# A change to a kernel

A Trainium2 kernel in raw Bass. Each change is traced through the code before it is run; then its result is given, and at the end why.

## The inputs

From the reference program:

~~~python
kernel_name = 'mk_flamingo_gated_d1_seqx_r8_ed53b6'
~~~

The reference program's inputs, by name, type and shape:

~~~text
x: float32 [32, 64, 256]
ctx_2048: float32 [32, 64, 256]
mask_BxS2_bk0: bool [32, 64]
g_xattn: float32 [1]
g_ffn: float32 [1]
L0_ffn_gate_w: float32 [16, 256]
L0_ffn_w1: float32 [16, 352, 256]
L0_ffn_w2: float32 [16, 256, 176]
L0_ffn_shared_w1: float32 [704, 256]
L0_ffn_shared_w2: float32 [256, 352]
~~~

## The kernel

This version passes the check below. Parts that the changes do not touch are left out, as marked.

~~~python
from contextlib import ExitStack
import concourse.bass as bass
from concourse import mybir
B, S, M, D = 32, 64, 64, 256
P = 128
N = B * S
T = N // P
BT = P // S
KC = D // P
G = 4
NGRP = T // G
GT = G * P
E, I, TOPK = 16, 176, 6
IC = 2
IR = I // IC
SI = 352
SC = -(-SI // P)
W1C = KC * 2 * I
ROW = D + E
U = 4
SLOT_TILES = (TOPK * N + E * (P - 1)) // P
ST = -(-SLOT_TILES // U) * U
EPS = 1e-5
MASKED = -1e30 * D ** 0.5
AHEAD = 3
C_IDENT, C_IOTA, C_TRI, C_K128, C_ID1, C_PAD, C_END = 0, 128, 256, 384, 400, 416, 417
HOT = 4
def srows(c):
    return min(P, SI - c * P)
def sparse_block(nc, x, ctx_n, ctx_t, mask, gates, gate_w, w1, w1s, w2, w2s, consts, sel, out):
    f32, f32r, f16 = mybir.dt.float32, mybir.dt.float32r, mybir.dt.float16
    u8, i32, u32 = mybir.dt.uint8, mybir.dt.int32, mybir.dt.uint32
    ALU, ACT, AX = mybir.AluOpType, mybir.ActivationFunctionType, mybir.AxisListType
    rows_dram = nc.dram_tensor("rows_dram", (N + P, ROW), f32, kind="Internal").ap()
    sums = [nc.dram_tensor(f"sum_{k}", (N + P, D), f32, kind="Internal").ap() for k in "xy"]
    with ExitStack() as stack:
        def sem(name):
            return stack.enter_context(nc.semaphore(name))
        def allocator(s):
            return lambda name, shape, dt=f32: s.enter_context(nc.sbuf_tensor(name, shape, dt))
# ... lines 41 to 44 left out
        rows = sb("rows", [P, G, ROW])
# ... lines 46 to 62 left out
        RAWC = max(W1C, SC * D)
        raw = sb("raw", [P, 4, RAWC])
# ... lines 65 to 83 left out
        act_s = sb("act_s", [P, 2, GT])
        hsh, hsl = sb("hsh", [P, SC, GT], f32r), sb("hsl", [P, SC, GT], f32r)
        zero = sb("zero", [P, ROW])
        first.close()
        HOT_BYTES = 2 * HOT * TOPK * (P + 2 * ST)
# ... lines 89 to 91 left out
        hot_tile01 = sb("hot_tile01", [P, HOT, TOPK, ST], f16)
# ... lines 93 to 106 left out
        bank = stack.enter_context(nc.psum_tensor("bank", [P, 8, 512], f32))
        xnT_ps = bank[:, 0:2, :].rearrange("p b (t c n) -> p (b t) c n", t=2, c=KC)
        read_ps = bank[:, 0:2, :].rearrange("p b (t n) -> p (b t) n", t=2)
        score_ps = bank[:, 2, :].rearrange("p (t n) -> p t n", t=G)
        x2T_ps = bank[:, 3, :].rearrange("p (t c n) -> p t c n", t=2, c=KC)
        logit_ps = bank[:, 3, 0:G * E].rearrange("p (t e) -> p t e", t=G)
        outs_ps = bank[:, 3, :].rearrange("p (t n) -> p t n", t=2)
        gate_ps, up_ps = [bank[:, 4, :], bank[:, 6, :]], [bank[:, 5, :], bank[:, 7, :]]
# ... lines 115 to 119 left out
        consts_in, x_arrived, ctx_arrived = sem("consts_in"), sem("x_arrived"), sem("ctx_arrived")
# ... lines 121 to 127 left out
        high_made, low_made = sem("high_made"), sem("low_made")
        gather_ids_made, scatter_ids_made = sem("gather_ids_made"), sem("scatter_ids_made")
        dma_allowed = sem("dma_allowed")
        high2_made, low2_made = sem("high2_made"), sem("low2_made")
        moments_made, rstd_made = sem("moments_made"), sem("rstd_made")
        xn_made, xnT_done, xnT_made = sem("xn_made"), sem("xnT_done"), sem("xnT_made")
        scored, max_made, exp_made = sem("scored"), sem("max_made"), sem("exp_made")
        probsT_done, probsT_made, readout_done = sem("probsT_done"), sem("probsT_made"), sem("readout_done")
        x2n_made = sem("x2n_made")
        x2T_done, xTh_made, xTl_made = sem("x2T_done"), sem("xTh_made"), sem("xTl_made")
        logits_done, logits_shifted, route_exp, weights_made = (
            sem("logits_done"), sem("logits_shifted"), sem("route_exp"), sem("weights_made"))
        s_up_done, s_tanh_made, s_act_made, s_high_made, s_low_made = (
            sem("s_up_done"), sem("s_tanh_made"), sem("s_act_made"), sem("s_high_made"), sem("s_low_made"))
        s_down_done, s_out_made = sem("s_down_done"), sem("s_out_made")
        ranked, places_made = sem("ranked"), sem("places_made")
        hot_made, hot_scaled, hot_used = (
            sem("hot_made"), sem("hot_scaled"), sem("hot_used"))
# ... lines 146 to 158 left out
        identity = const[:, C_IDENT:C_IDENT + P]
        def wait(eng, s, value):
            if not (isinstance(value, int) and value <= 0):
                eng.wait_ge(s, value)
        def groups(eng, body):
            body(0)
            with eng.Fori(1, NGRP - 1) as n:
                body(n)
        def slot_tiles(eng, step, turn=None):
            turn = turn or (lambda i: None)
            for i in range(2):
                experts = turn(i)
                for k in range(U):
                    step(i * U + k, k, i, experts)
            with eng.Fori(2, ST // U - 1) as i:
                experts = turn(i)
                for k in range(U):
                    step(i * U + k, k, i, experts)
            experts = turn(ST // U - 1)
            for j in range(ST - U, ST + AHEAD):
                step(j, j % U, j // U, experts)
        turns_made = [0]
        def turn_experts(eng, i, before):
            first = i - before
            turns_made[0] += 1
            regs = [eng.alloc_register(f"expert_{turns_made[0]}_{q}") for q in range((1 + before) * U)]
            eng.load(regs, tile_expert[0:1, bass.ds(first * U, len(regs))])
            return {q - before * U: bass.RuntimeValue.of_register_unchecked(reg, min_val=0, max_val=E - 1)
                    for q, reg in enumerate(regs)}
        def high2(act, q):
            act.wait_ge(raw2_in[q % 2], 16 * (q // 2 + 1))
            nc.scalar.copy(W2h[:, 2 * q:2 * q + 2, :, :].rearrange("p e c n -> p (e c n)"),
                           raw2[:, q % 2, :, :].rearrange("p e n -> p (e n)")).then_inc(high2_made, 1)
        @block.sync
        def _(sp):
            def load_x(g):
                wait(sp, moments_made, 2 * g - 1)
                wait(sp, x2_stored, (g - 1) * 16)
                sp.dma_start(x_in[:, g % 2, :, :],
                             x[bass.ds(g * GT, GT), :].rearrange("(t p) d -> p t d", p=P)).then_inc(x_arrived, 16)
            def load_ctx(g):
                wait(sp, moments_made, 2 * g)
                sp.dma_start(ctxT_in[:, :, :, :], ctx_t[:, bass.ds(g * G, G), :, :]).then_inc(ctx_arrived, 16)
                sp.dma_start(ctx_in[:, :, :], ctx_n[bass.ds(g * GT, GT), :].rearrange("(t p) d -> p t d", p=P)
                             ).then_inc(ctx_arrived, 16)
            def load_piece(k, src, cols, made):
                wait(sp, low_made, made)
                sp.dma_start(raw[:, k, 0:cols], src).then_inc(raw_in[k], 16)
            def store_x2(g):
                sp.wait_ge(moments_made, 2 * g + 2)
                sp.dma_start(sums[0][bass.ds(g * GT, GT), :].rearrange("(t p) d -> p t d", p=P),
                             x_in[:, g % 2, :, :]).then_inc(x2_stored, 16)
            def store_rows(g):
                sp.wait_ge(weights_made, g + 1)
                sp.dma_start(rows_dram[bass.ds(g * GT, GT), :].rearrange("(t p) d -> p t d", p=P),
                             rows[:, :, :]).then_inc(rows_stored, 16)
            def store_shared(g, h):
                sp.wait_ge(s_out_made, 2 * g + h + 1)
                sp.dma_start(sums[1][bass.ds(g * GT + h * 2 * P, 2 * P), :].rearrange("(t p) d -> p t d", p=P),
                             y[:, 2 * h:2 * h + 2, :]).then_inc(shared_stored[h], 16)
            load_x(0)
            for dst, src in ((const[:, :], consts), (mask_words[:, :, :], mask), (selector[:, :], sel),
                             (gates_in[:, :], gates), (raw_gate[:, :, :], gate_w)):
                sp.dma_start(dst, src).then_inc(consts_in, 16)
            load_ctx(0)
            load_piece(0, w1s[:, 0, :], 2 * SI, 0)
            load_piece(1, w1s[:, 1, :], 2 * SI, 0)
            load_piece(2, w2s[:, :], SC * D, 0)
            load_x(1)
            for k in range(4):
                load_piece((3 + k) % 4, w1[k, :, :], W1C, k)
            sp.wait_ge(zero_made, 1)
# ... lines 231 to 233 left out
            store_x2(0)
            load_ctx(1)
            def body(n):
                store_rows(n)
                for k in range(4):
                    sp.wait_ge(low_made, n * 4 + 4 + k)
                    sp.dma_start(raw[:, (3 + k) % 4, 0:W1C], w1[n * 4 + 4 + k, :, :]).then_inc(raw_in[(3 + k) % 4], 16)
                    if k == 1 and n + 2 < NGRP:
                        load_x(n + 2)
                store_shared(n, 0)
                store_x2(n + 1)
                if n + 2 < NGRP:
                    load_ctx(n + 2)
                store_shared(n, 1)
            for n in range(NGRP - 1):
                body(n)
            store_rows(3)
            store_shared(3, 0)
            store_shared(3, 1)
            sp.wait_ge(s_down_done, 2 * NGRP)
            for q in range(E // 2):
                if q >= 2:
# ... lines 256 to 271 left out
            sp.dma_start(out[(NGRP - 1) * GT:, :].rearrange("(t p) d -> p t d", p=P),
                         part[:, (NGRP - 1) % 2, 0, :, :]).then_inc(out_stored, 16)
            sp.wait_ge(out_stored, 16 * NGRP)
        @block.tensor
        def _(pe):
            def split_product(dst, lh, ll, rh, rl, start, stop):
                nc.tensor.matmul(dst, lh, rh, start=start, stop=False)
                nc.tensor.matmul(dst, lh, rl, start=False, stop=False)
                return nc.tensor.matmul(dst, ll, rh, start=False, stop=stop)
            def transpose_xn(g):
                pe.wait_ge(xn_made, g + 1)
                for t in range(G):
                    for c in range(KC):
                        end = nc.tensor.transpose(xnT_ps[:, t, c, :], xn[:, t, c * P:(c + 1) * P], identity)
                end.then_inc(xnT_done, 1)
            def scores(g):
                pe.wait_ge(ctx_arrived, g * 32 + 32)
                pe.wait_ge(xnT_made, g + 1)
                for t in range(G):
                    nc.tensor.matmul(score_ps[:, t, :], selector_r[:, :],
                                     bias[:, bass.ds(g * G + t, 1), :].rearrange("b t m -> b (t m)"),
                                     start=True, stop=False)
                    for c in range(KC):
                        end = nc.tensor.matmul(score_ps[:, t, :], xnT[:, t, c, :], ctxT_in[:, t, c, :],
                                               start=False, stop=c == KC - 1)
                end.then_inc(scored, 1)
            def transpose_probs(g):
                pe.wait_ge(exp_made, g + 1)
                for t in range(G):
                    end = nc.tensor.transpose(score_ps[:, t, :], probs[:, t, :], identity)
                end.then_inc(probsT_done, 1)
            def readout(g):
                pe.wait_ge(probsT_made, g + 1)
                for t in range(G):
                    end = nc.tensor.matmul(read_ps[:, t, :], probsT[:, t, :], ctx_in[:, t, :], start=True, stop=True)
                end.then_inc(readout_done, 1)
            def transpose_x2n(g, h):
                if h == 0:
                    pe.wait_ge(x2n_made, g + 1)
                    wait(pe, s_out_made, 2 * g)
                else:
                    pe.wait_ge(xTl_made, 2 * g + 1)
                for t in range(2):
                    for c in range(KC):
                        end = nc.tensor.transpose(x2T_ps[:, t, c, :], rows[:, 2 * h + t, c * P:(c + 1) * P], identity)
                end.then_inc(x2T_done, 1)
            def logits(g):
                pe.wait_ge(xTl_made, 2 * g + 2)
                for t in range(G):
                    n = 0
                    for a in (xTh, xTl):
                        for b in (Gh, Gl):
                            for c in range(KC):
                                end = nc.tensor.matmul(logit_ps[:, t, :], a[:, c * GT + t * P:c * GT + (t + 1) * P],
                                                       b[:, c, :], start=n == 0, stop=n == 7)
                                n += 1
                end.then_inc(logits_done, 1)
            def shared_up(g, c):
                pe.wait_ge(xTl_made, 2 * g + 2)
                wait(pe, s_act_made, 3 * g + c - 1)
                r = srows(c)
                for dst, at in ((gate_ps[c % 2], 0), (up_ps[c % 2], SI)):
                    for k in range(KC):
                        a = slice(at + c * P, at + c * P + r)
                        tok = slice(k * GT, (k + 1) * GT)
                        end = split_product(dst[0:r, :], W1sh[:, k, a], W1sl[:, k, a], xTh[:, tok], xTl[:, tok],
                                            k == 0, k == KC - 1)
                end.then_inc(s_up_done, 1)
            def shared_down(g, h):
                pe.wait_ge(s_low_made, 3 * g + 3)
                if h == 0:
                    pe.wait_ge(route_exp, g + 1)
                else:
                    pe.wait_ge(s_out_made, 2 * g + 1)
                for t in range(2):
                    for c in range(SC):
                        r, tok = srows(c), slice((2 * h + t) * P, (2 * h + t + 1) * P)
                        end = split_product(outs_ps[:, t, :], hsh[0:r, c, tok], hsl[0:r, c, tok],
                                            W2sh[0:r, c, :], W2sl[0:r, c, :], c == 0, c == SC - 1)
                end.then_inc(s_down_done, 1)
            pe.wait_ge(consts_in, 16 * 5)
            pe.wait_ge(valid_reduced, 1)
            nc.tensor.matmul(valid_ps, selector[:, :], any_valid[:, :], start=True, stop=True).then_inc(valid_spread, 1)
            transpose_xn(0)
            pe.wait_ge(bias_made, 1)
            pe.wait_ge(gate_parts, 2)
            scores(0)
            transpose_probs(0)
            readout(0)
            pe.wait_ge(valid_made, 1)
            pe.wait_ge(low_made, 3)
            def body(n):
                transpose_x2n(n, 0)
                transpose_x2n(n, 1)
                shared_up(n, 0)
                logits(n)
                transpose_xn(n + 1)
                shared_up(n, 1)
                scores(n + 1)
                shared_up(n, 2)
                transpose_probs(n + 1)
                shared_down(n, 0)
                readout(n + 1)
                shared_down(n, 1)
            groups(pe, body)
            n = NGRP - 1
# ... lines 378 to 382 left out
            pe.wait_ge(routing_consts, 1)
            pe.wait_ge(weights_made, NGRP)
            nc.tensor.matmul(bank[:, 0, 0:(T + 1) * E], ones[:, :], zeros16[:, :], start=True, stop=False)
            nc.tensor.matmul(bank[:, 0, 0:T * E], tri[:, :], chosen[:, :, :].rearrange("p t e -> p (t e)"),
# ... lines 387 to 405 left out
                def transpose_rows(j1, k1, i1):
                    pe.wait_ge(gathered[k1], i1 * 16 + 16)
                    wait(pe, c_xTl_made, j1 - 1)
                    for c in range(KC):
                        end = nc.tensor.transpose(gT_ps[:, k1 % 2, c * P:(c + 1) * P],
                                                  rows[:, k1, c * P:(c + 1) * P], identity)
                    end.then_inc(c_xT_done, 1)
# ... lines 413 to 453 left out
        def _(act):
            def copy_xnT(g):
                act.wait_ge(xnT_done, g + 1)
                nc.scalar.copy(xnT[:, :, :, :].rearrange("p t c n -> p (t c n)"),
                               bank[:, 0:2, :].rearrange("p b n -> p (b n)")).then_inc(xnT_made, 1)
            def exp_scores(g):
                act.wait_ge(max_made, g + 1)
                for t in range(G):
                    end = nc.scalar.activation(probs[:, t, :], score_ps[:, t, :], ACT.Exp, bias=small[:, 1, t:t + 1],
                                               scale=D ** -0.5, accum_out=small[:, 2, t:t + 1])
                end.then_inc(exp_made, 1)
            def copy_probsT(g):
                act.wait_ge(probsT_done, g + 1)
                nc.scalar.copy(probsT[:, :, :].rearrange("p t n -> p (t n)"), bank[:, 2, :]).then_inc(probsT_made, 1)
            def high_x2n(g, h):
                act.wait_ge(x2T_done, 2 * g + h + 1)
                nc.scalar.copy(xTh[:, :].rearrange("p (c t n) -> p t c n", c=KC, t=G)[:, 2 * h:2 * h + 2, :, :],
                               x2T_ps).then_inc(xTh_made, 1)
            def exp_logits(g):
                act.wait_ge(logits_shifted, g + 1)
                nc.scalar.activation(router[:, 0, :, :], router[:, 1, :, :], ACT.Exp).then_inc(route_exp, 1)
            def shared_tanh(g, c):
                act.wait_ge(s_up_done, 3 * g + c + 1)
                wait(act, s_low_made, 3 * g + c - (1 if c else 0))
                r = srows(c)
                nc.scalar.activation(act_s[0:r, c % 2, :], gate_ps[c % 2][0:r, :], ACT.Tanh, scale=0.5
                                     ).then_inc(s_tanh_made, 1)
            def shared_high(g, c):
                act.wait_ge(s_act_made, 3 * g + c + 1)
                if c == 0:
                    wait(act, s_down_done, 2 * g)
                r = srows(c)
                nc.scalar.copy(hsh[0:r, c, :], act_s[0:r, c % 2, :]).then_inc(s_high_made, 1)
            def shared_out(g, h):
                act.wait_ge(s_down_done, 2 * g + h + 1)
                wait(act, shared_stored[h], g * 16)
                nc.scalar.copy(y[:, 2 * h:2 * h + 2, :], outs_ps).then_inc(s_out_made, 1)
            def high(k, dst, cols, value):
                act.wait_ge(raw_in[k], value)
                nc.scalar.copy(dst, raw[:, k, 0:cols]).then_inc(high_made, 1)
            def high_expert(e, k, value):
                high(k, W1h[:, bass.ds(e, 1), :, :].rearrange("p e c n -> p (e c n)"), W1C, value)
# ... lines 496 to 501 left out
            high(1, W1sh[:, 1, :], 2 * SI, 16)
            exp_scores(0)
            copy_probsT(0)
            high(2, W2sh[:, :, :].rearrange("p c n -> p (c n)"), SC * D, 16)
            for k in range(4):
                high_expert(k, (3 + k) % 4, 16 if k == 0 else 32)
            def body(n):
                def expert(k):
                    high_expert(n * 4 + 4 + k, (3 + k) % 4, n * 16 + (32 if k == 0 else 48))
                high_x2n(n, 0)
                high_x2n(n, 1)
                shared_tanh(n, 0)
                shared_high(n, 0)
                copy_xnT(n + 1)
                exp_logits(n)
                expert(0)
                shared_tanh(n, 1)
                shared_high(n, 1)
                exp_scores(n + 1)
                expert(1)
                shared_tanh(n, 2)
                shared_high(n, 2)
                copy_probsT(n + 1)
                expert(2)
                shared_out(n, 0)
                expert(3)
                shared_out(n, 1)
            groups(act, body)
            n = NGRP - 1
# ... lines 531 to 551 left out
            def step(j, k, i, experts):
                static = isinstance(j, int)
                def high_rows(j1, k1):
                    act.wait_ge(c_xT_done, j1 + 1)
                    nc.scalar.copy(xTh[:, (k1 % 2) * 2 * P:(k1 % 2 + 1) * 2 * P], gT_ps[:, k1 % 2, 0:2 * P]
                                   ).then_inc(c_xTh_made, 1)
# ... lines 558 to 569 left out
                if (not static) or 2 <= j <= ST + 1:
# ... lines 571 to 573 left out
                    nc.scalar.copy(y[:, k2, :], y_ps[:, k2 % 2, 0:D]).then_inc(c_y_made, 1)
            act.wait_ge(shared_stored[0], 16 * NGRP)
            act.wait_ge(shared_stored[1], 16 * NGRP)
            slot_tiles(act, step)
        @block.vector
        def _(dve):
            def chained(ins, value):
                ins.then_inc(vector_step, 1)
                dve.wait_ge(vector_step, value)
            def chain_over():
                dve.sem_clear(vector_step)
            def x_tile(g, t):
                return x_in[:, bass.ds(g % 2, 1), t, :].rearrange("p g d -> p (g d)")
            def moments_of(k, g):
                first = 2 if k else 1
                for t in range(G):
                    end = nc.vector.bn_stats(stats[:, k, t, :],
                                             x_tile(g, t))
                chained(end, first)
                for t in range(G):
                    end = nc.vector.bn_aggr(moments[:, k, t, :], stats[:, k, t, :])
                end.then_inc(moments_made, 1)
                chain_over()
            def norm(g, k, dst):
                dve.wait_ge(rstd_made, 2 * g + k + 1)
                for t in range(G):
                    end = nc.vector.tensor_scalar(dst[:, t, 0:D],
                                                  x_tile(g, t),
                                                  moments[:, k, t, 0:1], newton[:, k, 7, t:t + 1],
                                                  ALU.subtract, ALU.mult)
                return end
            def norm_x(g):
                norm(g, 0, xn).then_inc(xn_made, 1)
            def score_max(g):
                dve.wait_ge(scored, g + 1)
                chained(nc.vector.tensor_reduce(out=small[:, 0, :], in_=score_ps, axis=AX.X, op=ALU.max), 1)
                nc.vector.tensor_scalar(small[:, 1, :], small[:, 0, :], -(D ** -0.5), None, ALU.mult
                                        ).then_inc(max_made, 1)
                chain_over()
            def attend(g):
                dve.wait_ge(exp_made, g + 1)
                chained(nc.vector.reciprocal(small[:, 3, :], small[:, 2, :]), 1)
                chained(nc.vector.tensor_tensor(small[:, 4, :], small[:, 3, :], valid_gate[:, bass.ds(g * G, G)],
                                                ALU.mult), 2)
                chain_over()
                dve.wait_ge(readout_done, g + 1)
                for t in range(G):
                    xt = x_tile(g, t)
                    end = nc.vector.scalar_tensor_tensor(out=xt, in0=read_ps[:, t, :], scalar=small[:, 4, t:t + 1],
                                                         in1=xt, op0=ALU.mult, op1=ALU.add)
                chained(end, 1)
                moments_of(1, g)
            def norm_x2(g):
                wait(dve, rows_stored, g * 16)
                norm(g, 1, rows).then_inc(x2n_made, 1)
            def low_x2n(g, h):
                dve.wait_ge(xTh_made, 2 * g + h + 1)
                view = [a.rearrange("p (c t n) -> p t c n", c=KC, t=G)[:, 2 * h:2 * h + 2, :, :]
                        for a in (xTl[:, :], xTh[:, :].bitcast(f32))]
                for t in range(2):
                    end = nc.vector.tensor_tensor(view[0][:, t, :, :], x2T_ps[:, t, :, :], view[1][:, t, :, :],
                                                  ALU.subtract)
                end.then_inc(xTl_made, 1)
            def route(g):
                dve.wait_ge(logits_done, g + 1)
                chained(nc.vector.tensor_reduce(out=rsmall[:, 0, :], in_=logit_ps, axis=AX.X, op=ALU.max), 1)
                nc.vector.tensor_tensor(router[:, 1, :, :], logit_ps,
                                        rsmall[:, 0, :].unsqueeze(2).to_broadcast([P, G, E]), ALU.subtract
                                        ).then_inc(logits_shifted, 1)
                dve.wait_ge(route_exp, g + 1)
                chained(nc.vector.tensor_reduce(out=rsmall[:, 1, :], in_=router[:, 0, :, :], axis=AX.X, op=ALU.add), 2)
                chained(nc.vector.reciprocal(rsmall[:, 2, :], rsmall[:, 1, :]), 3)
                chained(nc.vector.tensor_tensor(router[:, 1, :, :], router[:, 0, :, :],
                                                rsmall[:, 2, :].unsqueeze(2).to_broadcast([P, G, E]), ALU.mult), 4)
                for t in range(G):
                    end = nc.vector.max(out=top8[:, t, :], in_=router[:, 1, t, :])
                chained(end, 5)
                chained(nc.vector.memset(top8[:, :, TOPK:8], -1.0), 6)
                for t in range(G):
                    end = nc.vector.match_replace(out=router[:, 2, t, :], in_to_replace=top8[:, t, :],
                                                  in_values=router[:, 1, t, :], imm_value=-1.0)
                chained(end, 7)
                now = chosen[:, bass.ds(g * G, G), :]
                chained(nc.vector.tensor_scalar(now, router[:, 2, :, :], 0.0, None, ALU.is_lt), 8)
                nc.vector.scalar_tensor_tensor(out=rows[:, :, D:ROW], in0=router[:, 1, :, :], scalar=half_tanh[:, :],
                                               in1=now, op0=ALU.mult, op1=ALU.mult).then_inc(weights_made, 1)
                chain_over()
            def shared_act(g, c):
                r = srows(c)
                a = act_s[0:r, c % 2, :]
                dve.wait_ge(s_tanh_made, 3 * g + c + 1)
                chained(nc.vector.scalar_tensor_tensor(out=a, in0=a, scalar=1.0, in1=gate_ps[c % 2][0:r, :],
                                                       op0=ALU.add, op1=ALU.mult), 1)
                nc.vector.scalar_tensor_tensor(out=a, in0=a, scalar=half_tanh[0:r, :], in1=up_ps[c % 2][0:r, :],
                                               op0=ALU.mult, op1=ALU.mult).then_inc(s_act_made, 1)
                chain_over()
            def one_hots(t):
                if t >= HOT:
                    dve.wait_ge(hot_used, t - HOT + 1)
                for of, number, width in ((hot_slot, slot_no, P), (hot_tile01, tile_no, ST)):
                    end = nc.vector.tensor_tensor(of[:, t % HOT, :, :],
                                                  iota[:, 0:width].unsqueeze(1).to_broadcast([P, TOPK, width]),
                                                  number[:, t, 0:TOPK].unsqueeze(2).to_broadcast([P, TOPK, width]),
                                                  ALU.is_equal)
                end.then_inc(hot_made, 1)
# ... lines 679 to 691 left out
            nc.vector.tensor_scalar(valid_gate[:, :], valid_ps, gate_tanh[:, 0:1], None, ALU.mult
                                    ).then_inc(valid_made, 1)
            norm_x(0)
            score_max(0)
            nc.vector.tensor_copy(iota[:, :], const[:, C_IOTA:C_IOTA + P])
            nc.vector.tensor_copy(tri[:, :], const[:, C_TRI:C_TRI + P])
            nc.vector.memset(ones[:, :], 1.0)
            nc.vector.memset(prefix[:, :, :], 0.0)
            nc.vector.memset(zeros16[:, :], 0.0).then_inc(routing_consts, 1)
            attend(0)
            norm_x2(0)
            def body(n):
                low_x2n(n, 0)
                dve.wait_ge(x_arrived, n * 16 + 32)
                low_x2n(n, 1)
                moments_of(0, n + 1)
                shared_act(n, 0)
                norm_x(n + 1)
                route(n)
                shared_act(n, 1)
                score_max(n + 1)
                shared_act(n, 2)
                attend(n + 1)
                norm_x2(n + 1)
            groups(dve, body)
            n = NGRP - 1
            low_x2n(n, 0)
            low_x2n(n, 1)
            shared_act(n, 0)
            route(n)
            shared_act(n, 1)
            dve.wait_ge(ranked, 1)
            over = wide[:, 0, :].rearrange("p (e k) -> p e k", e=E)
            chained(nc.vector.tensor_tensor(over, rank_ps[:, T, :].unsqueeze(2).to_broadcast([P, E, T]),
                                            const[:, C_K128:C_K128 + T].unsqueeze(1).to_broadcast([P, E, T]),
# ... lines 727 to 754 left out
                                  ).then_inc(places_made, 1)
            chain_over()
            shared_act(n, 2)
            dve.wait_ge(places_made, 1)
            for t in range(T):
                one_hots(t)
            dve.wait_ge(hot_used, T)
            chained(nc.vector.tensor_scalar(wide[:, 0, 0:ST], inverse_ps, 0.0, const[:, C_PAD:C_PAD + 1],
# ... lines 763 to 770 left out
                def low_rows(j1, k1):
                    dve.wait_ge(c_xTh_made, j1 + 1)
                    at = slice((k1 % 2) * 2 * P, (k1 % 2 + 1) * 2 * P)
                    nc.vector.tensor_tensor(xTl[:, at], gT_ps[:, k1 % 2, 0:2 * P], xTh[:, at].bitcast(f32),
                                            ALU.subtract).then_inc(c_xTl_made, 1)
                def ids(ring, j1, k1, made):
                    nc.vector.tensor_copy(ring[:, k1:k1 + 1], slot_ids[:, bass.ds(j1, 1)]).then_inc(made, 1)
# ... lines 778 to 811 left out
        def _(pool):
            def rstd(g, k):
                n = newton[:, k, :, :]
                step = [0]
                def chained(ins):
                    step[0] += 1
                    ins.then_inc(pool_step, 1)
                    pool.wait_ge(pool_step, step[0])
                pool.wait_ge(moments_made, 2 * g + k + 1)
                chained(nc.gpsimd.tensor_tensor(n[:, 0, :], moments[:, k, :, 1], eps[:, :], ALU.add))
                nc.gpsimd.tensor_scalar(n[:, 1, :], n[:, 0, :], -0.5, None, ALU.mult)
                chained(nc.gpsimd.tensor_scalar(n[:, 2, :].bitcast(i32), n[:, 0, :].bitcast(i32), -0.5,
                                                float(0x5f3759df), ALU.mult, ALU.add))
                for src, dst in ((2, 5), (5, 6), (6, 7)):
                    chained(nc.gpsimd.tensor_tensor(n[:, 3, :], n[:, src, :], n[:, src, :], ALU.mult))
                    chained(nc.gpsimd.tensor_tensor(n[:, 4, :], n[:, 3, :], n[:, 1, :], ALU.mult))
                    chained(nc.gpsimd.tensor_scalar(n[:, 3, :], n[:, 4, :], 1.5, None, ALU.add))
                    end = nc.gpsimd.tensor_tensor(n[:, dst, :], n[:, 3, :], n[:, src, :], ALU.mult)
                    if dst < 7:
                        chained(end)
                end.then_inc(rstd_made, 1)
                pool.sem_clear(pool_step)
            def low(dst, k, high, cols, value):
                pool.wait_ge(high_made, value)
                nc.gpsimd.tensor_tensor(dst, raw[:, k, 0:cols], high, ALU.subtract).then_inc(low_made, 1)
            def low_expert(e, k, value):
                low(W1l[:, bass.ds(e, 1), :, :].rearrange("p e c n -> p (e c n)"), k,
                    W1h[:, bass.ds(e, 1), :, :].bitcast(f32).rearrange("p e c n -> p (e c n)"), W1C, value)
            def shared_low(g, c):
                pool.wait_ge(s_high_made, 3 * g + c + 1)
                r = srows(c)
                nc.gpsimd.tensor_tensor(hsl[0:r, c, :], act_s[0:r, c % 2, :], hsh[0:r, c, :].bitcast(f32),
                                        ALU.subtract).then_inc(s_low_made, 1)
            nc.gpsimd.memset(eps[:, :], EPS).then_inc(pool_step, 1)
            pool.wait_ge(pool_step, 1)
            pool.sem_clear(pool_step)
            rstd(0, 0)
            for k in range(2):
                low(W1sl[:, k, :], k, W1sh[:, k, :].bitcast(f32), 2 * SI, k + 1)
            rstd(0, 1)
            low(W2sl[:, :, :].rearrange("p c n -> p (c n)"), 2, W2sh[:, :, :].bitcast(f32).rearrange("p c n -> p (c n)"),
                SC * D, 3)
            for k in range(4):
                low_expert(k, (3 + k) % 4, 4 + k)
            def body(n):
                def expert(k):
                    low_expert(n * 4 + 4 + k, (3 + k) % 4, n * 4 + 8 + k)
                rstd(n + 1, 0)
                shared_low(n, 0)
                expert(0)
                shared_low(n, 1)
                expert(1)
                shared_low(n, 2)
                expert(2)
                rstd(n + 1, 1)
                expert(3)
            groups(pool, body)
            for c in range(SC):
                shared_low(NGRP - 1, c)
            for q in range(E // 2):
                pool.wait_ge(high2_made, q + 1)
                at = slice(2 * q, 2 * q + 2)
                nc.gpsimd.tensor_tensor(W2l[:, at, :, :].rearrange("p e c n -> p (e c n)"),
                                        raw2[:, q % 2, :, :].rearrange("p e n -> p (e n)"),
                                        W2h[:, at, :, :].bitcast(f32).rearrange("p e c n -> p (e c n)"),
                                        ALU.subtract).then_inc(low2_made, 1)
            def no_wait_in_dma():
                pool.sem_inc(dma_allowed, 1)
            def gather(j, k):
                pool.wait_ge(gather_ids_made, j + 1)
                no_wait_in_dma()
                nc.gpsimd.indirect_dma_start(
                    out=rows[:, k, :], out_offset=None, in_=rows_dram,
                    in_offset=bass.IndirectOffsetOnAxis(ap=gather_ids[:, k:k + 1], axis=0),
                    bounds_check=N + P - 1).then_inc(gathered[k], 16)
# ... lines 887 to 911 left out
def kernel(x, ctx_2048, mask_BxS2_bk0, g_xattn, g_ffn, L0_ffn_gate_w, L0_ffn_w1, L0_ffn_w2,
# ... lines 913 to 943 left out
    args = {k: nc.dram_tensor("in_" + k, a.shape, mybir.dt.from_np(a.dtype), kind="ExternalInput").ap()
            for k, a in arrays.items()}
    out = nc.dram_tensor("out", (N, D), mybir.dt.float32, kind="ExternalOutput").ap()
# ... lines 947 to 950 left out
~~~

## The check

Each version is built for the chip and then run in the instruction-level simulator with its race detector on. The run must end, and the outputs must be finite and agree with the reference within bounds. A version can fail by a data race, a semaphore race, a deadlock, NaN or inf, wrong values, a read of memory that it has not written, or a refusal by the build. The simulator fills memory that was never written with NaN and refuses most reads of bytes that still belong to an earlier tile. The race detector takes semaphore waits and drains, with what follows from them, as order. Queue order serves between TensorE's matmuls and transposes, except in the row-tile case below; on another engine it does not order a compute instruction's write after an earlier compute instruction's read, whatever the distance. It also counts as data races, when nothing orders them, two engines on one PSUM bank and 32-partition quadrant, reads included; two matmuls from different row tiles of one tiling mode into one bank and quadrant; and two Pool instructions in which different Q7 cores both read or both write the same 16 partitions, the cores being counted from each operand's start partition. A wait on an engine's compute instruction covers its earlier compute instructions. Most reads of SBUF or PSUM bytes last written under another tensor's name are refused, padding included.

## Change 1, to the kernel above

~~~diff
--- before.py
+++ after.py
@@ -108,7 +108,7 @@
         xnT_ps = bank[:, 0:2, :].rearrange("p b (t c n) -> p (b t) c n", t=2, c=KC)
         read_ps = bank[:, 0:2, :].rearrange("p b (t n) -> p (b t) n", t=2)
         score_ps = bank[:, 2, :].rearrange("p (t n) -> p t n", t=G)
-        x2T_ps = bank[:, 3, :].rearrange("p (t c n) -> p t c n", t=2, c=KC)
+        x2T_ps = [bank[:, b, :].rearrange("p (t c n) -> p t c n", t=2, c=KC) for b in (3, 6)]
         logit_ps = bank[:, 3, 0:G * E].rearrange("p (t e) -> p t e", t=G)
         outs_ps = bank[:, 3, :].rearrange("p (t n) -> p t n", t=2)
         gate_ps, up_ps = [bank[:, 4, :], bank[:, 6, :]], [bank[:, 5, :], bank[:, 7, :]]
@@ -129,7 +129,8 @@
         gather_ids_made, scatter_ids_made = sem("gather_ids_made"), sem("scatter_ids_made")
         dma_allowed = sem("dma_allowed")
         high2_made, low2_made = sem("high2_made"), sem("low2_made")
-        moments_made, rstd_made = sem("moments_made"), sem("rstd_made")
+        moments_made = [sem("moments_made"), sem("moments2_made")]
+        rstd_made = [sem("rstd_made"), sem("rstd2_made")]
         xn_made, xnT_done, xnT_made = sem("xn_made"), sem("xnT_done"), sem("xnT_made")
         scored, max_made, exp_made = sem("scored"), sem("max_made"), sem("exp_made")
         probsT_done, probsT_made, readout_done = sem("probsT_done"), sem("probsT_made"), sem("readout_done")
@@ -162,8 +163,9 @@
                 eng.wait_ge(s, value)
         def groups(eng, body):
             body(0)
-            with eng.Fori(1, NGRP - 1) as n:
+            with eng.Fori(1, NGRP - 2) as n:
                 body(n)
+            body(NGRP - 2, front=False)
         def slot_tiles(eng, step, turn=None):
             turn = turn or (lambda i: None)
             for i in range(2):
@@ -192,12 +194,13 @@
         @block.sync
         def _(sp):
             def load_x(g):
-                wait(sp, moments_made, 2 * g - 1)
+                wait(sp, moments_made[0], g)
                 wait(sp, x2_stored, (g - 1) * 16)
+                wait(sp, x2n_made, g - 1)
                 sp.dma_start(x_in[:, g % 2, :, :],
                              x[bass.ds(g * GT, GT), :].rearrange("(t p) d -> p t d", p=P)).then_inc(x_arrived, 16)
             def load_ctx(g):
-                wait(sp, moments_made, 2 * g)
+                wait(sp, moments_made[1], g)
                 sp.dma_start(ctxT_in[:, :, :, :], ctx_t[:, bass.ds(g * G, G), :, :]).then_inc(ctx_arrived, 16)
                 sp.dma_start(ctx_in[:, :, :], ctx_n[bass.ds(g * GT, GT), :].rearrange("(t p) d -> p t d", p=P)
                              ).then_inc(ctx_arrived, 16)
@@ -205,7 +208,7 @@
                 wait(sp, low_made, made)
                 sp.dma_start(raw[:, k, 0:cols], src).then_inc(raw_in[k], 16)
             def store_x2(g):
-                sp.wait_ge(moments_made, 2 * g + 2)
+                sp.wait_ge(moments_made[1], g + 1)
                 sp.dma_start(sums[0][bass.ds(g * GT, GT), :].rearrange("(t p) d -> p t d", p=P),
                              x_in[:, g % 2, :, :]).then_inc(x2_stored, 16)
             def store_rows(g):
@@ -221,10 +224,10 @@
                              (gates_in[:, :], gates), (raw_gate[:, :, :], gate_w)):
                 sp.dma_start(dst, src).then_inc(consts_in, 16)
             load_ctx(0)
+            load_x(1)
             load_piece(0, w1s[:, 0, :], 2 * SI, 0)
             load_piece(1, w1s[:, 1, :], 2 * SI, 0)
             load_piece(2, w2s[:, :], SC * D, 0)
-            load_x(1)
             for k in range(4):
                 load_piece((3 + k) % 4, w1[k, :, :], W1C, k)
             sp.wait_ge(zero_made, 1)
@@ -234,16 +237,16 @@
             store_x2(0)
             load_ctx(1)
             def body(n):
-                store_rows(n)
+                if n + 2 < NGRP:
+                    load_x(n + 2)
                 for k in range(4):
                     sp.wait_ge(low_made, n * 4 + 4 + k)
                     sp.dma_start(raw[:, (3 + k) % 4, 0:W1C], w1[n * 4 + 4 + k, :, :]).then_inc(raw_in[(3 + k) % 4], 16)
-                    if k == 1 and n + 2 < NGRP:
-                        load_x(n + 2)
-                store_shared(n, 0)
+                store_rows(n)
                 store_x2(n + 1)
                 if n + 2 < NGRP:
                     load_ctx(n + 2)
+                store_shared(n, 0)
                 store_shared(n, 1)
             for n in range(NGRP - 1):
                 body(n)
@@ -280,6 +283,7 @@
                 return nc.tensor.matmul(dst, ll, rh, start=False, stop=stop)
             def transpose_xn(g):
                 pe.wait_ge(xn_made, g + 1)
+                wait(pe, moments_made[1], g)
                 for t in range(G):
                     for c in range(KC):
                         end = nc.tensor.transpose(xnT_ps[:, t, c, :], xn[:, t, c * P:(c + 1) * P], identity)
@@ -310,10 +314,10 @@
                     pe.wait_ge(x2n_made, g + 1)
                     wait(pe, s_out_made, 2 * g)
                 else:
-                    pe.wait_ge(xTl_made, 2 * g + 1)
+                    wait(pe, s_act_made, 3 * g - 1)
                 for t in range(2):
                     for c in range(KC):
-                        end = nc.tensor.transpose(x2T_ps[:, t, c, :], rows[:, 2 * h + t, c * P:(c + 1) * P], identity)
+                        end = nc.tensor.transpose(x2T_ps[h][:, t, c, :], rows[:, 2 * h + t, c * P:(c + 1) * P], identity)
                 end.then_inc(x2T_done, 1)
             def logits(g):
                 pe.wait_ge(xTl_made, 2 * g + 2)
@@ -326,17 +330,18 @@
                                                        b[:, c, :], start=n == 0, stop=n == 7)
                                 n += 1
                 end.then_inc(logits_done, 1)
-            def shared_up(g, c):
+            def shared_up(g, c, parts=(0, 1)):
                 pe.wait_ge(xTl_made, 2 * g + 2)
                 wait(pe, s_act_made, 3 * g + c - 1)
                 r = srows(c)
-                for dst, at in ((gate_ps[c % 2], 0), (up_ps[c % 2], SI)):
+                for dst, at in [((gate_ps[c % 2], 0), (up_ps[c % 2], SI))[q] for q in parts]:
                     for k in range(KC):
                         a = slice(at + c * P, at + c * P + r)
                         tok = slice(k * GT, (k + 1) * GT)
                         end = split_product(dst[0:r, :], W1sh[:, k, a], W1sl[:, k, a], xTh[:, tok], xTl[:, tok],
                                             k == 0, k == KC - 1)
-                end.then_inc(s_up_done, 1)
+                if 1 in parts:
+                    end.then_inc(s_up_done, 1)
             def shared_down(g, h):
                 pe.wait_ge(s_low_made, 3 * g + 3)
                 if h == 0:
@@ -358,20 +363,23 @@
             scores(0)
             transpose_probs(0)
             readout(0)
+            transpose_xn(1)
             pe.wait_ge(valid_made, 1)
             pe.wait_ge(low_made, 3)
-            def body(n):
+            def body(n, front=True):
                 transpose_x2n(n, 0)
                 transpose_x2n(n, 1)
                 shared_up(n, 0)
                 logits(n)
-                transpose_xn(n + 1)
+                scores(n + 1)
                 shared_up(n, 1)
-                scores(n + 1)
-                shared_up(n, 2)
                 transpose_probs(n + 1)
+                shared_up(n, 2, (0,))
+                readout(n + 1)
+                shared_up(n, 2, (1,))
+                if front:
+                    transpose_xn(n + 2)
                 shared_down(n, 0)
-                readout(n + 1)
                 shared_down(n, 1)
             groups(pe, body)
             n = NGRP - 1
@@ -468,7 +476,7 @@
             def high_x2n(g, h):
                 act.wait_ge(x2T_done, 2 * g + h + 1)
                 nc.scalar.copy(xTh[:, :].rearrange("p (c t n) -> p t c n", c=KC, t=G)[:, 2 * h:2 * h + 2, :, :],
-                               x2T_ps).then_inc(xTh_made, 1)
+                               x2T_ps[h]).then_inc(xTh_made, 1)
             def exp_logits(g):
                 act.wait_ge(logits_shifted, g + 1)
                 nc.scalar.activation(router[:, 0, :, :], router[:, 1, :, :], ACT.Exp).then_inc(route_exp, 1)
@@ -502,29 +510,31 @@
             high(1, W1sh[:, 1, :], 2 * SI, 16)
             exp_scores(0)
             copy_probsT(0)
+            copy_xnT(1)
             high(2, W2sh[:, :, :].rearrange("p c n -> p (c n)"), SC * D, 16)
             for k in range(4):
                 high_expert(k, (3 + k) % 4, 16 if k == 0 else 32)
-            def body(n):
+            def body(n, front=True):
                 def expert(k):
                     high_expert(n * 4 + 4 + k, (3 + k) % 4, n * 16 + (32 if k == 0 else 48))
                 high_x2n(n, 0)
                 high_x2n(n, 1)
+                expert(0)
                 shared_tanh(n, 0)
                 shared_high(n, 0)
-                copy_xnT(n + 1)
                 exp_logits(n)
-                expert(0)
+                exp_scores(n + 1)
                 shared_tanh(n, 1)
                 shared_high(n, 1)
-                exp_scores(n + 1)
+                copy_probsT(n + 1)
                 expert(1)
+                expert(2)
                 shared_tanh(n, 2)
                 shared_high(n, 2)
-                copy_probsT(n + 1)
-                expert(2)
+                if front:
+                    copy_xnT(n + 2)
+                expert(3)
                 shared_out(n, 0)
-                expert(3)
                 shared_out(n, 1)
             groups(act, body)
             n = NGRP - 1
@@ -582,6 +592,11 @@
                 dve.wait_ge(vector_step, value)
             def chain_over():
                 dve.sem_clear(vector_step)
+            def shared_low(g, c):
+                dve.wait_ge(s_high_made, 3 * g + c + 1)
+                r = srows(c)
+                nc.vector.tensor_tensor(hsl[0:r, c, :], act_s[0:r, c % 2, :], hsh[0:r, c, :].bitcast(f32),
+                                        ALU.subtract).then_inc(s_low_made, 1)
             def x_tile(g, t):
                 return x_in[:, bass.ds(g % 2, 1), t, :].rearrange("p g d -> p (g d)")
             def moments_of(k, g):
@@ -592,10 +607,10 @@
                 chained(end, first)
                 for t in range(G):
                     end = nc.vector.bn_aggr(moments[:, k, t, :], stats[:, k, t, :])
-                end.then_inc(moments_made, 1)
+                end.then_inc(moments_made[k], 1)
                 chain_over()
             def norm(g, k, dst):
-                dve.wait_ge(rstd_made, 2 * g + k + 1)
+                dve.wait_ge(rstd_made[k], g + 1)
                 for t in range(G):
                     end = nc.vector.tensor_scalar(dst[:, t, 0:D],
                                                   x_tile(g, t),
@@ -631,7 +646,7 @@
                 view = [a.rearrange("p (c t n) -> p t c n", c=KC, t=G)[:, 2 * h:2 * h + 2, :, :]
                         for a in (xTl[:, :], xTh[:, :].bitcast(f32))]
                 for t in range(2):
-                    end = nc.vector.tensor_tensor(view[0][:, t, :, :], x2T_ps[:, t, :, :], view[1][:, t, :, :],
+                    end = nc.vector.tensor_tensor(view[0][:, t, :, :], x2T_ps[h][:, t, :, :], view[1][:, t, :, :],
                                                   ALU.subtract)
                 end.then_inc(xTl_made, 1)
             def route(g):
@@ -692,26 +707,35 @@
             nc.vector.tensor_scalar(valid_gate[:, :], valid_ps, gate_tanh[:, 0:1], None, ALU.mult
                                     ).then_inc(valid_made, 1)
             norm_x(0)
+            dve.wait_ge(x_arrived, 32)
+            moments_of(0, 1)
             score_max(0)
             nc.vector.tensor_copy(iota[:, :], const[:, C_IOTA:C_IOTA + P])
             nc.vector.tensor_copy(tri[:, :], const[:, C_TRI:C_TRI + P])
             nc.vector.memset(ones[:, :], 1.0)
             nc.vector.memset(prefix[:, :, :], 0.0)
             nc.vector.memset(zeros16[:, :], 0.0).then_inc(routing_consts, 1)
+            norm_x(1)
             attend(0)
             norm_x2(0)
-            def body(n):
+            def body(n, front=True):
                 low_x2n(n, 0)
-                dve.wait_ge(x_arrived, n * 16 + 32)
+                if front:
+                    dve.wait_ge(x_arrived, n * 16 + 48)
                 low_x2n(n, 1)
-                moments_of(0, n + 1)
+                if front:
+                    moments_of(0, n + 2)
                 shared_act(n, 0)
-                norm_x(n + 1)
                 route(n)
+                score_max(n + 1)
+                shared_low(n, 0)
                 shared_act(n, 1)
-                score_max(n + 1)
+                if front:
+                    norm_x(n + 2)
+                shared_low(n, 1)
+                attend(n + 1)
                 shared_act(n, 2)
-                attend(n + 1)
+                shared_low(n, 2)
                 norm_x2(n + 1)
             groups(dve, body)
             n = NGRP - 1
@@ -719,7 +743,9 @@
             low_x2n(n, 1)
             shared_act(n, 0)
             route(n)
+            shared_low(n, 0)
             shared_act(n, 1)
+            shared_low(n, 1)
             dve.wait_ge(ranked, 1)
             over = wide[:, 0, :].rearrange("p (e k) -> p e k", e=E)
             chained(nc.vector.tensor_tensor(over, rank_ps[:, T, :].unsqueeze(2).to_broadcast([P, E, T]),
@@ -755,6 +781,7 @@
                                   ).then_inc(places_made, 1)
             chain_over()
             shared_act(n, 2)
+            shared_low(n, 2)
             dve.wait_ge(places_made, 1)
             for t in range(T):
                 one_hots(t)
@@ -817,7 +844,7 @@
                     step[0] += 1
                     ins.then_inc(pool_step, 1)
                     pool.wait_ge(pool_step, step[0])
-                pool.wait_ge(moments_made, 2 * g + k + 1)
+                pool.wait_ge(moments_made[k], g + 1)
                 chained(nc.gpsimd.tensor_tensor(n[:, 0, :], moments[:, k, :, 1], eps[:, :], ALU.add))
                 nc.gpsimd.tensor_scalar(n[:, 1, :], n[:, 0, :], -0.5, None, ALU.mult)
                 chained(nc.gpsimd.tensor_scalar(n[:, 2, :].bitcast(i32), n[:, 0, :].bitcast(i32), -0.5,
@@ -829,7 +856,7 @@
                     end = nc.gpsimd.tensor_tensor(n[:, dst, :], n[:, 3, :], n[:, src, :], ALU.mult)
                     if dst < 7:
                         chained(end)
-                end.then_inc(rstd_made, 1)
+                end.then_inc(rstd_made[k], 1)
                 pool.sem_clear(pool_step)
             def low(dst, k, high, cols, value):
                 pool.wait_ge(high_made, value)
@@ -837,37 +864,29 @@
             def low_expert(e, k, value):
                 low(W1l[:, bass.ds(e, 1), :, :].rearrange("p e c n -> p (e c n)"), k,
                     W1h[:, bass.ds(e, 1), :, :].bitcast(f32).rearrange("p e c n -> p (e c n)"), W1C, value)
-            def shared_low(g, c):
-                pool.wait_ge(s_high_made, 3 * g + c + 1)
-                r = srows(c)
-                nc.gpsimd.tensor_tensor(hsl[0:r, c, :], act_s[0:r, c % 2, :], hsh[0:r, c, :].bitcast(f32),
-                                        ALU.subtract).then_inc(s_low_made, 1)
             nc.gpsimd.memset(eps[:, :], EPS).then_inc(pool_step, 1)
             pool.wait_ge(pool_step, 1)
             pool.sem_clear(pool_step)
             rstd(0, 0)
             for k in range(2):
                 low(W1sl[:, k, :], k, W1sh[:, k, :].bitcast(f32), 2 * SI, k + 1)
+            rstd(1, 0)
             rstd(0, 1)
             low(W2sl[:, :, :].rearrange("p c n -> p (c n)"), 2, W2sh[:, :, :].bitcast(f32).rearrange("p c n -> p (c n)"),
                 SC * D, 3)
             for k in range(4):
                 low_expert(k, (3 + k) % 4, 4 + k)
-            def body(n):
+            def body(n, front=True):
                 def expert(k):
                     low_expert(n * 4 + 4 + k, (3 + k) % 4, n * 4 + 8 + k)
-                rstd(n + 1, 0)
-                shared_low(n, 0)
+                if front:
+                    rstd(n + 2, 0)
                 expert(0)
-                shared_low(n, 1)
                 expert(1)
-                shared_low(n, 2)
                 expert(2)
                 rstd(n + 1, 1)
                 expert(3)
             groups(pool, body)
-            for c in range(SC):
-                shared_low(NGRP - 1, c)
             for q in range(E // 2):
                 pool.wait_ge(high2_made, q + 1)
                 at = slice(2 * q, 2 * q + 2)
~~~

### Trace

1. The diff, hunk by hunk.
- `x2T_ps` becomes two views, banks 3 and 6.
- `moments_made` and `rstd_made` become pairs, one per k.
- `groups` runs body(0), Fori body(1), body(2, front=False).
- SP: `load_x` waits change; `load_ctx` and `store_x2` use `moments_made[1]`; load_x(1) moves earlier. In the body load_x(n+2) leads, and store_rows and store_shared(n,0) move later.
- PE: `transpose_xn` gains a wait; `transpose_x2n` h=1 waits on `s_act_made`; `shared_up` gains `parts`; transpose_xn runs one group ahead, and scores and readout move.
- ACT: high_x2n takes bank h; copy_xnT runs ahead, experts move.
- DVE: `shared_low` arrives from Pool (`hsl`, `act_s`, `hsh`); x moments and norm run a group ahead; the tail gains three shared_low calls.
- Pool: rstd(1,0) in the prologue, rstd(n+2,0) in the body; the shared_low calls go.

2. Loop counts. T=16, NGRP=4. PE transposes xn 0 and 1 in the prologue, 2 in body(0), 3 in body(1). DVE norm_x, ACT copy_xnT and Pool rstd(.,0) cover the same indices. Body(2) takes scores(3), readout(3) and attend(3) with no front. Every group occurs once.

3. Bank 6 is also `gate_ps[1]`. Could transpose_x2n(g,1) overwrite gates still being read? It waits on `s_act_made, 3*g - 1`: for g=1 that is 2, the act of c=1 in group 0, which follows its tanh. For g=3 it is 8, again c=1 of group 2. c=2 uses banks 4 and 5. The reverse, shared_up(g,1) writing bank 6, follows `xTl_made, 2*g + 2`, hence low_x2n(g,1), which waited on the ACT copy. For g=0 the wait is skipped; any earlier valid_ps read is covered by `pe.wait_ge(valid_made, 1)`. The view holds 2*2*128=512 fp32, one bank.

4. The removed `xTl_made, 2*g + 1` wait guarded bank 3 between halves. Logits now writes bank 3 only after 2g+2; transpose h=0 of the next group waits s_out_made 2g. DVE reading bank 3 while PE writes bank 6 is two different banks, which the Trainium skill's PSUM page states does not collide.

5. Does shared_up(g,0) wait long enough for bank 4? `3*g-1` is one short of act c=2 in group g-1. Its other wait, xTl_made 2g+2, is a DVE increment made after shared_act(g-1,2) in DVE's stream, so the completed wait covers it. In the new body shared_act(n,2) still precedes low_x2n(n+1,·). For c=2, 3g+1 covers both halves of c=0; part (0,) carries no increment and part (1,) carries the only one.

6. Banks 0 and 1: xnT_ps and read_ps. transpose_xn(n+2) follows readout(n+1); who ensures attend(n+1) has read it? `wait(pe, moments_made[1], g)` with g=n+2: attend(n+1) ends in moments_of(1,n+1), raising it to n+2. For g=1 the value is 1, from attend(0). Readout(n+1) overwrites xnT_ps only after scores(n+1) waited xnT_made n+2. Buffer xnT: copy_xnT(n+2) waits xnT_done n+3, and PE issued scores(n+1) earlier in order. Buffer xn: norm_x(n+2) follows score_max(n+1), whose scored wait n+2 lies past transpose_xn(n+1).

7. x_in slots. load_x(2) writes slot 0: it waits moments_made[0]≥2, x2_stored≥16, x2n_made≥1. The last says norm_x2(0) finished, attend(0) and its statistics before it; the store is complete. load_x(3): 3, 32, 2, the same for slot 1. The store of the next group is issued later in SP's stream, so 16 and 32 cannot be made up of mixed completions. x_arrived: DVE waits 32 in the prologue, 48 in body(0), 64 in body(1); each next load waits for the preceding group's moments, so only one load is in flight.

8. moments and newton, k=0. moments_of(0,2) could overwrite values norm_x(1) reads. Its bn_aggr follows `chained(end, first)`, which waits for a later DVE instruction than norm_x(1). Pool's rstd(1,0) reads were awaited by norm_x(1). Pool's rstd(2,0) writes newton after moments_made[0]=3, issued behind norm_x(1). vector_step is 0 before moments_of(0,1), since the old score_max(0) used value 1 at that very point; chain_over restores 0.

9. shared_low on VectorE: three SBUF operands, both inputs starting at partition 0. RAW: s_high_made 3g+c+1 covers hsh, and ACT's wait on s_act_made covers act_s. WAR on hsl: shared_high(g,0) waited s_down_done 2g. WAR on act_s: tanh c=0 and c=1 wait s_low_made 3g, c=2 waits 3g+1. hsh in the next group is written after s_act_made, behind the DVE reads. The rows of c=2 are 96 in all operands.

10. Prologue deadlock? SP issues load_x(1) after moments_made[0]=1, which needs x 0, already issued. DVE moments_of(0,1) then runs; norm_x(1) needs Pool rstd(1,0), behind low 0 and 1, needing pieces 0 and 1 and ACT high(1), which stands before exp_scores(0). attend(0) needs exp_scores(0) and readout(0), both ahead of ACT's copy_xnT(1) and PE's transpose_xn(1). Pool rstd(0,1) then frees low 3. Lines preceding moments_of(0,0) and ACT's early highs are left out (partly left out: kernel, step 10).

11. Body deadlock, n=1. SP load_x(3) needs norm_x2(1), finished at DVE body(0)'s end. Pieces need low_made 8..11, from Pool body(0). ACT expert(0) gets raw_in, tanh 0, DVE act 0, route with exp_logits, scores(2), score_max(2), exp_scores(2), low 0. tanh 1 has shared_up(1,1); DVE act 1, norm_x(3) with rstd(3,0), low 1. PE transpose_probs, up part 0, readout(2); DVE attend(2). tanh 2, act 2, low 2. norm_x2(2) needs rows_stored 32: SP store_rows(1) after piece 3, whose low_made 11 belongs to the previous body. rstd(2,1) needs experts 0..2, high before tanh 2 on ACT. transpose_xn(3), copy_xnT(3), expert(3), then shared_down 0 and shared_out alternate. No cycle.

12. Small scores state. score_max(n+1) rewrites small 1 only after scores(n+1), behind transpose_probs(n), which waited exp_made(n). probs and probsT are covered similarly; bank 2 is rewritten only after readout(n) waited probsT_made. The ctx reload waits moments_made[1]≥g, past readout(g-1).

13. Tail. DVE low 0 and 1 precede `ranked`; low 2 follows act 2. ACT's tail is left out (partly left out: kernel, step 13). Pool's lost shared_low waits: W2l writes wait high2_made, whose raw2 loads follow s_down_done 8, which needs s_low_made 12. Memory reused there stays ordered. rows norm_x2(n+1) still waits rows_stored.

14. Weighing. No printed line leaves an unordered pair or a cycle. The riskiest access is transpose_x2n(g,1) into bank 6, closed by `wait(pe, s_act_made, 3 * g - 1)`; next is transpose_xn ahead into banks 0 and 1, closed by `wait(pe, moments_made[1], g)`. The forecast is a pass, the unseen tails being the remaining doubt.

Verdict before the run: it passes the check (chance of passing: 86 in 100).

### Result

The version failed with a data race.

~~~text
RaceCondition: Single-core race (core 0)
WRITE(hot_tile01) without proper synchronization with prior op READ(raw) which is Pool instruction #145, but this WRITE is only synchronized with Pool instructions through #144.
Prior Instruction I-3530 :  PL TensorTensor wait:S[high_made]>=19 out=[dt.float32r@W1l_set+10560:[[11264, 128], [1, 704]]] in=[dt.float32@raw_set+1536:[[3072, 128], [1, 704]], dt.float32@W1h_set+10560:[[11264, 128], [1, 704]]] op=AluOpType.subtract  update:S[low_made]++1
Current Instruction I-2830 : DVE TensorTensor out=[dt.float16@hot_tile01_set:[[2688, 128], [1, 672]]] in=[dt.float16@iota_set:[[128, 128], [0, 6], [1, 112]], dt.float16@tile_no_set:[[128, 128], [1, 6], [0, 112]]] op=AluOpType.is_equal  update:S[hot_made]++1
~~~

## Trying a fix

The current line is DVE's `one_hots` write of `hot_tile01`. The prior line is Pool's `low_expert` for expert 15: 10560/704 = 15, and `raw` offset 1536 is slot 2 at stride 768. The two tensors evidently share bytes once `first` is closed. Before the change, `shared_tanh(3, 2)` waited for `s_low_made` 10, raised by Pool's `shared_low(3, 0)` after that read, and DVE waited on the tanh. Moving `shared_low` to DVE severed this link, against step 13. DVE must wait for `low_made` 2 + 1 + 16 = 19. Placed before DVE's `shared_low(n, 0)` in the tail, that wait passes on through `s_low_made` to ACT, to PE and, by `s_down_done`, to SP's `raw2` loads, which likely reuse freed bytes too. A wait only before `one_hots` would miss those.

~~~diff
--- before.py
+++ after.py
@@ -744,4 +744,5 @@
             shared_act(n, 0)
             route(n)
+            dve.wait_ge(low_made, E + 3)
             shared_low(n, 0)
             shared_act(n, 1)
~~~

The wait covers Pool's last `low_expert` before any `s_low_made` of group 3, so the old order is restored for every engine behind it. Pool reaches 19 from ACT's `expert(3)` of body(2) and DVE's `attend(3)`, neither of which needs the DVE tail, so no cycle appears. The count is exactly 19 and only Pool raises it. Left-out allocations and tails could still hide a second overlap, which is the main doubt. Chance of passing: 86 in 100.

The patched version passed the check.

The pass confirms that DVE lacked an order behind Pool's last `raw` read; it was not run on a chip. This cures the fault. The placement also holds `shared_low(3, 0)`, `shared_act(3, 1)` and the rank arithmetic behind Pool's expert 15, so DVE gives up that overlap. That `raw2` loads reuse the freed bytes was a guess at left-out lines. A wait directly before `one_hots` is another place for the reported pair.

## Why change 1 failed

A compute instruction's write to reused bytes needs a wait that covers the earlier read by another engine; the message shows such a pair. Before the change, DVE's `shared_act(3, 2)` waited `s_tanh_made` ≥ 12, behind Pool's own `shared_low(3, 0)`. Afterwards DVE's last printed link to Pool is `rstd_made[1]` ≥ 4, one call too early. The Trainium skill's architecture overview calls unsynchronised access a real hazard, so a chip is exposed; whether the timing overlaps there is not run.

The trace in hindsight. Step 13 went wrong. It took up "Pool's lost shared_low waits" but followed only W2l and `raw2`, then said "Memory reused there stays ordered". The 12 on `s_low_made` it relied on is now reached by DVE increments and says nothing about Pool's last read of `raw`. Step 9 likewise tested the moved call only on `act_s`, `hsh` and `hsl`.

No step visited `first.close()` followed by the allocation of `hot_tile01`, nor the first write in `one_hots`. Step 13 passed over `dve.wait_ge(places_made, 1)` without asking which Pool instruction DVE had waited for. Listing DVE's printed waits on Pool increments before `one_hots`, after the change, leaves `rstd_made`, whose last increment precedes `expert(3)`. Printed waits on `low_made` in the failing version end at 15 on SP (2·4+4+3) and 3 on PE, and neither covers 19. The finding of step 14, that no printed line leaves an unordered pair, is false. The patched version closes the pair with one wait in DVE's tail.

To carry over. When an instruction moves to another engine, its semaphore stops vouching for the old engine's earlier work that the new engine has not waited for: list every wait that reached the old engine through it, and check each later access that relied on such a wait to follow a read or write of the old engine, including writes to memory allocated over released buffers.
